# A change to a kernel

A Trainium2 kernel in raw Bass. Each change is traced through the code before it is run; then its result is given, and at the end why.

## The inputs

From the reference program:

~~~python
kernel_name = 'mk_macaron_d1_jaxref_r8_3c3bdf'
~~~

The reference program's inputs, by name, type and shape:

~~~text
L0_attn_x: float32 [1, 1024, 256]
L0_attn_Wq: float32 [256, 256]
L0_attn_bq: float32 [256]
L0_attn_Wk: float32 [256, 64]
L0_attn_bk: float32 [64]
L0_attn_Wv: float32 [256, 64]
L0_attn_bv: float32 [64]
L0_attn_Wo: float32 [256, 256]
L0_attn_bo: float32 [256]
L0_ffn_gate_w: float32 [16, 256]
L0_ffn_sgate_w: float32 [1, 256]
L0_ffn_w13: float32 [16, 352, 256]
L0_ffn_w2: float32 [16, 256, 176]
L0_ffn_shared_gate_up_w: float32 [1408, 256]
L0_ffn_shared_down_w: float32 [256, 704]
~~~

## The kernel

This version passes the check below. Parts that the changes do not touch are left out, as marked.

~~~python
import concourse.bass as bass
from concourse import mybir
from contextlib import ExitStack
F32, F16, BF16, I32 = mybir.dt.float32, mybir.dt.float16, mybir.dt.bfloat16, mybir.dt.int32
ALU, ACT, AX = mybir.AluOpType, mybir.ActivationFunctionType, mybir.AxisListType
P = 128
T, D = 1024, 256
TT = T // P
KC = D // P
NE, FE, FS = 16, 176, 704
TOPK = 4
FEXP = NE * FE
MX = FEXP // P
MT = -(-(FEXP + FS) // P)
FR = FEXP + FS - (MT - 1) * P
assert 2 * FR == P
NS = MT - MX
NX = T * 4 // P + NE - 1
FB = FE - P
WGU = 2 * KC * FE
WE_N = 2 * WGU + 4 * D
# ... lines 22 to 27 stand in the diff
NC = 2
CH = T // NC
TPC = TT // NC
NH, NKV, HD = 32, 8, 8
GQ = NH // NKV
QW, KW = NH * HD, NKV * HD
QKV = QW + 2 * KW
ROW = 32
GLO = P // ROW
GHI = NKV // GLO
EPS = 1e-5
WS = 64.0
NEG = -1.0e30
SCALE = HD ** -0.5
RING = 3
ORDER = (2, 3, 7, 6, 5, 4, 1, 0)
# ... lines 44 to 67 left out
    n, last = 0, None
# ... lines 69 to 82 left out
        kind, t = e[0], e[1]
# ... lines 84 to 114 left out
    free, done, ring, events, at = [0.0] * 4, {}, [0.0] * RING, [], [0] * 4
    def start(e):
        ops, after = work(e)
# ... lines 118 to 134 left out
        for engine, cost in work(e)[0]:
# ... lines 136 to 148 left out
    jobs = [("S", s) for s in range(NS)]
# ... lines 150 to 160 left out
def build(nc, x_in, w_in, gate_in, qkvo_in, bias_in, rope_in, ident_in, mask_in, out):
    ctx = ExitStack()
    with ctx:
        def sb(name, shape, dt):
            return ctx.enter_context(nc.sbuf_tensor(name, shape, dt))
        def sem(name):
# ... lines 167 to 174 stand in the diff
        W_ex = sb("W_ex", [P, NE, WE_N], F16)
        gate_f = sb("gate_f", [P, KC, NG], F32)
        gate_h = sb("gate_h", [P, 2, KC, NG], F16)
        qkvo_h = sb("qkvo_h", [P, 2, KC, QKV + D], F16)
        bias = sb("bias", [P, QKV + D], F32)
        rope = sb("rope", [P, 2, TT, HD], F32)
        ident = sb("ident", [P, P], F32)
# ... lines 182 to 192 stand in the diff
        xgT = R2[:, 0:512].bitcast(F16).rearrange("p (s n) -> p s n", s=2)
        hTe = R2[:, 512:896].bitcast(F16).rearrange("p (s n) -> p s n", s=2)
        h_hl = R2[:, 896:1280].bitcast(F16).rearrange("p (s a n) -> p s a n", s=2, a=2)
        sg_e = R2[:, 1280:1632].rearrange("p (s n) -> p s n", s=2)
        h_e = R2[:, 1632:1984].rearrange("p (s n) -> p s n", s=2)
# ... lines 198 to 213 stand in the diff
        vals = sb("vals", [P, TT, NKV, 32], F32)
        qkv = sb("qkv", [P, 2, QKV], F32)
        rot_a = sb("rot_a", [P, 2, QW + KW], F32)
        maskf = rot_a[:, 0, 0:2 * P].rearrange("p (a n) -> p a n", a=2)
        rot_b = sb("rot_b", [P, 2, QW + KW], F32)
# ... lines 219 to 231 stand in the diff
        tab_e = o_tok[0:1, 32:80].bitcast(I32)
        tab_r = o_tok[0:1, 80:128].bitcast(I32)
# ... lines 234 to 243 left out
        den = sb("den", [P, TT, 2], F32)
        rden = sb("rden", [P, TT, 2], F32)
# ... lines 246 to 259 stand in the diff
        s_w = [sem(f"s_w{i}") for i in range(NST)]
        s_dve = sem("s_dve")
        s_pool = sem("s_pool")
        s_iota = sem("s_iota")
        s_whi = sem("s_whi")
        s_wlo = sem("s_wlo")
# ... lines 266 to 277 left out
        s_sel = sem("s_sel")
        s_rank = sem("s_rank")
# ... lines 280 to 286 stand in the diff
        s_sg = [sem(f"s_sg{c}") for c in range(NC)]
        s_v = [sem(f"s_v{c}") for c in range(NC)]
# ... lines 289 to 291 left out
        s_shared = sem("s_shared")
        s_xg = [sem(f"s_xg{i}") for i in range(8)]
# ... lines 294 to 298 left out
        s_hhie = sem("s_hhie")
        s_hloe = sem("s_hloe")
# ... lines 301 to 309 stand in the diff
        s_ready = sem("s_ready")
        s_xb = sem("s_xb")
# ... lines 312 to 326 left out
        NK = TT * TOPK
        jobs = staging_jobs()
# ... lines 329 to 333 left out
        x_bank, gu_bank, h_bank, y_bank = bank[2:4], bank[0:2], bank[4:6], bank[6:8]
        def filled(eng, e):
            eng.wait_ge(s_fill[turn[e] % RING], turn[e] // RING + 1)
            return ring_bank[turn[e] % RING]
        def taken(eng, e):
# ... lines 339 to 344 stand in the diff
            kind, i = jobs[j]
            src = stage[:, j % NST, :]
# ... lines 347 to 350 left out
            if kind == "P":
                out = []
                for half in range(2):
                    tile = src[:, half * 2 * D:(half + 1) * 2 * D].rearrange("p (u k n) -> p k u n", u=2, k=KC)
                    for e, f, c, n in expert_spans(i + half):
                        to = W_ex[:, e, part * WGU:(part + 1) * WGU].rearrange("p (k u f) -> p k u f", k=KC, u=2)
                        out += [(to[:, k, :, f:f + n], tile[:, k, :, c:c + n]) for k in range(KC)]
                return out
            rows, off = (P, OFF_A) if kind == "A" else (64 + FB, OFF_B)
            return [(W_ex[0:rows, NG_E * i:NG_E * (i + 1), off + part * D:off + (part + 1) * D],
                     src[0:rows].rearrange("p (e n) -> p e n", e=NG_E))]
        def jobs_of_position(s, c):
            counts = (1, 1, 2, 2, 2, 2, 2, 2, 3, 3, 3, 3)
            first = 1 + sum(counts[:2 * s + c])
# ... lines 365 to 393 stand in the diff
                    sp.wait_ge(s_pad, 16 * NE * (f + 1))
# ... lines 395 to 419 stand in the diff
                if t == TPC - 1:
# ... lines 421 to 443 stand in the diff
                nc.gpsimd.iota(e_row[:], pattern=[[CAP, NE]], base=1, channel_multiplier=0,
                               allow_small_or_imprecise_dtypes=True)
                nc.gpsimd.iota(step128[:], pattern=[[P, TT]], base=0, channel_multiplier=0,
# ... lines 447 to 470 stand in the diff
                for t in range(TT):
# ... lines 472 to 495 stand in the diff
                taken(pool, ("pj", t))
                if t >= 2:
# ... lines 498 to 500 left out
                nc.gpsimd.tensor_tensor(ra.rearrange("p (h d) -> p h d", d=HD),
                                        qkv[:, t % 2, 0:QW + KW].rearrange("p (h d) -> p h d", d=HD),
                                        cos, ALU.mult).then_inc(s_pool, 1)
                pool.wait_ge(s_pool, 3 + t)
                pool.wait_ge(s_swap, t + 1)
                nc.gpsimd.tensor_tensor(ra, ra, rot_b[:, t % 2], ALU.add).then_inc(s_rot, 1)
            pool.wait_ge(s_xn, 2 * TT)
            for t in range(TT):
# ... lines 509 to 516 stand in the diff
                act.wait_ge(s_w[j % NST], 16 * loads_up_to(j))
                parts = job_parts(j, 0)
# ... lines 519 to 524 stand in the diff
                    half = slice(h * TPC, h * TPC + tiles)
                    nc.scalar.activation(sd[:, half], mv[:, half, 1], ACT.Sqrt).then_inc(s_sd, 1)
                def high_part(t):
                    act.wait_ge(s_xn, r * TT + t + 1)
                    nc.scalar.activation(x_hl[:, t, 0, :], xn[:, t, :], ACT.Copy).then_inc(s_xh, 1)
                def evacuate(t):
                    act.wait_ge(s_xps, r * TT + t + 1)
                    ps = bank[t % 4][:, 0:256].bitcast(F16).rearrange("p (a k n) -> p a k n", a=2, k=KC)
                    nc.scalar.activation(xT[:, :, :, t * P:(t + 1) * P], ps, ACT.Copy).then_inc(s_xT, 1)
# ... lines 534 to 560 left out
            def tokens_out(n):
# ... lines 562 to 564 left out
                nc.scalar.activation(xgT[:, n % 2, :], x_bank[n % 2][:, 0:256].bitcast(F16),
                                     ACT.Copy).then_inc(s_xgT, 1)
            def silu_expert(n):
# ... lines 568 to 570 left out
                nc.scalar.activation(sg_e[:, n % 2, :], gu_bank[n % 2][:, 0:FE], ACT.Silu,
                                     scale=1.0 / WS).then_inc(s_sge, 1)
            def high_expert(n):
                act.wait_ge(s_he, n + 1)
# ... lines 575 to 585 stand in the diff
                for s in range(NS):
                    for c in range(NC):
# ... lines 588 to 592 left out
                for s in range(-1, NX + 2):
                    n = f * NX + s
                    if s + 1 < NX:
# ... lines 596 to 603 stand in the diff
            ffn(0)
            layer_norm(1)
            for e in events:
                kind, t = e[0], e[1]
                if kind == "sp":
                    act.wait_ge(s_rot, t + 1)
                    if t == 0:
                        act.wait_ge(s_ready, 2)
# ... lines 612 to 615 left out
                    nc.scalar.activation(kaug[:, t].rearrange("p h (a d) -> p h a d", d=HD)[:, :, 0:2, :],
                                         k.to_broadcast([P, NKV, 2, HD]), ACT.Copy).then_inc(s_qkhi, 1)
                elif kind == "kx":
                    ps = filled(act, e)[:, 0:P].bitcast(F16).rearrange("p (a n) -> p a n", a=GHI)
                    for g in range(GLO):
                        rows = slice(ROW * g, ROW * (g + 1))
# ... lines 622 to 629 stand in the diff
                elif kind == "q2":
                    ps = filled(act, e)[:, 0:GQ * P // 2].bitcast(F16)
                    nc.scalar.activation(qT2[:, t % 4].rearrange("p a n -> p (a n)"), ps,
                                         ACT.Copy).then_inc(free_of(e), 1)
# ... lines 634 to 658 left out
        def _(dve):
            chain = [0]
            def link(ins):
                chain[0] += 1
                ins.then_inc(s_dve, 1)
                dve.wait_ge(s_dve, chain[0])
            def layer_norm(r):
                def statistics(h):
                    tiles = range(h * TPC, (h + 1) * TPC) if r < 2 else ORDER[-2:]
                    for t in tiles:
# ... lines 669 to 675 stand in the diff
                    link(ins)
                    for t in tiles:
# ... lines 678 to 680 left out
                    nc.vector.tensor_scalar(var, var, EPS, None, ALU.add).then_inc(s_var, 1)
                def normalise(t):
                    if t == 0 or (t == TPC and r < 2):
                        h = t // TPC
                        dve.wait_ge(s_sd, 2 * r + h + 1)
                        half = slice(t, t + TPC if r < 2 else TT)
# ... lines 687 to 689 left out
                def low_part(t):
                    dve.wait_ge(s_xh, r * TT + t + 1)
                    nc.vector.tensor_tensor(x_hl[:, t, 1, :], xn[:, t, :], x_hl[:, t, 0, :],
                                            ALU.subtract).then_inc(s_xl[1], 1)
                statistics(0)
                if r == 0:
                    dve.wait_ge(s_const, N_CONST)
                    nc.vector.tensor_copy(ident16[:], ident[:]).then_inc(s_ident, 1)
# ... lines 698 to 704 stand in the diff
                    normalise(t)
                    if t > TPC:
                        low_part(t - 1)
                low_part(TT - 1)
            def router(f):
# ... lines 710 to 726 left out
                link(nc.vector.memset(top[:, :, TOPK:8], -1.0))
                for t in range(TT):
# ... lines 729 to 735 stand in the diff
                link(nc.vector.scalar_tensor_tensor(out=keys, in0=rest[:, :, 0:NE], scalar=0.0, in1=keys,
                                                    op0=ALU.is_lt, op1=ALU.mult))
            def slots(f):
                dve.wait_ge(s_rank, f + 1)
                ins = nc.vector.tensor_copy(rank, bank[7][:, 0:(TT + 1) * NE])
                ins.then_inc(s_rank_read, 1)
                dve.wait_ge(s_rank_read, f + 1)
                if f == 0:
                    dve.wait_ge(s_iota, 1)
                chosen(key, e_row[:])
                for t in range(TT):
                    ins = nc.vector.max(key8[:, t, :], key[:, t, :])
                link(ins)
                nc.vector.tensor_scalar(slot[:], key8[:, :, 0:TOPK], -1.0, None, ALU.add).then_inc(s_slot, 1)
            def tables(f):
                count = rank[:, TT * NE:(TT + 1) * NE]
                link(nc.vector.tensor_tensor(over, count.unsqueeze(2).to_broadcast([P, NE, TT]),
                                             step128[:].unsqueeze(1).to_broadcast([P, NE, TT]), ALU.is_gt))
# ... lines 754 to 792 stand in the diff
                    ins = nc.vector.scalar_tensor_tensor(out=to, in0=src, scalar=WS, in1=hi, op0=ALU.mult,
                                                         op1=ALU.subtract)
                ins.then_inc(s_wlo, 1)
            def gated(f, s, c):
                n, rows = f * NS + s, FR if s == NS - 1 else P
# ... lines 798 to 803 left out
            def low(f, s, c):
                n, rows = f * NS + s, FR if s == NS - 1 else P
# ... lines 806 to 814 left out
            def gated_expert(n):
# ... lines 816 to 818 left out
                nc.vector.scalar_tensor_tensor(out=h_e[:, n % 2, :], in0=gu_bank[n % 2][:, FE:2 * FE], scalar=1.0 / WS,
                                               in1=sg_e[:, n % 2, :], op0=ALU.mult, op1=ALU.mult).then_inc(s_he, 1)
            def hidden_out(n):
                dve.wait_ge(s_hp, n + 1)
                if n >= 2:
                    dve.wait_ge(s_ye, n - 1)
                nc.vector.tensor_copy(hTe[:, n % 2, :], h_bank[n % 2][:, 0:192].bitcast(F16)).then_inc(s_hTe, 1)
            def low_expert(n):
# ... lines 827 to 880 stand in the diff
            nc.vector.scalar_tensor_tensor(out=gate_h[:, 1], in0=gate_f[:], scalar=WS, in1=gate_h[:, 0],
# ... lines 882 to 888 stand in the diff
                if kind == "va":
# ... lines 890 to 895 left out
                elif kind == "pj":
                    ps = filled(dve, e)
# ... lines 898 to 955 left out
                elif kind == "f2a":
                    dve.wait_ge(s_ohi, t + 1)
                    nc.vector.tensor_tensor(o_hl[:, 1], o_tok[:], o_hl[:, 0], ALU.subtract).then_inc(s_olo, 1)
                elif kind == "f3":
                    ps = filled(dve, e)
                    t = ORDER[t]
                    dve.wait_ge(s_xb, t + 1)
                    nc.vector.scalar_tensor_tensor(out=x_res[:, t, :], in0=ps[:, 0:D], scalar=1.0 / WS,
                                                   in1=x_res[:, t, :], op0=ALU.mult,
# ... lines 965 to 971 stand in the diff
                n = 0
# ... lines 973 to 978 left out
            def layer_norm(r, tiles=range(TT)):
                for t in tiles:
# ... lines 981 to 983 left out
                    ps = bank[t % 4][:, 0:256].bitcast(F16)
# ... lines 985 to 1002 left out
            def down(f, s, c):
                rows = FR if s == NS - 1 else P
# ... lines 1005 to 1011 left out
            def tokens(n):
                pe.wait_ge(s_xg[n % 8], 16 * (n // 8 + 1))
                if n >= 2:
# ... lines 1015 to 1021 stand in the diff
                if f == 0 and s < NE and s % NG_E == 0:
                    pe.wait_ge(s_wlo, group_jobs[s // NG_E])
# ... lines 1024 to 1032 left out
            def hidden(n):
# ... lines 1034 to 1036 left out
                ps = h_bank[n % 2][:, 0:192].bitcast(F16)
# ... lines 1038 to 1042 left out
                ins.then_inc(s_hp, 1)
            def expert_down(f, s, e):
# ... lines 1045 to 1051 stand in the diff
                o, h = y_bank[n % 2][:, 0:D], hTe[:, n % 2, :]
                nc.tensor.matmul(o, h[:, 0:P], rows(0, OFF_A), start=True, stop=False)
# ... lines 1054 to 1056 left out
                nc.tensor.matmul(o, h[0:FB, 2 * P:3 * P], rows(1, OFF_B, FB), start=False,
                                 stop=True).then_inc(s_ye, 1)
# ... lines 1059 to 1249 left out
    after = np.triu(np.full((P, P), NEG, f32), 1)
# ... lines 1251 to 1259 left out
~~~

## The check

Each version is built for the chip and then run in the instruction-level simulator with its race detector on. The run must end, and the outputs must be finite and agree with the reference within bounds. A version can fail by a data race, a semaphore race, a deadlock, NaN or inf, wrong values, a read of memory that it has not written, or a refusal by the build. The simulator fills memory that was never written with NaN and refuses most reads of bytes that still belong to an earlier tile.

## Change 1, to the kernel above

~~~diff
--- before.py
+++ after.py
@@ -22,6 +22,7 @@
 OFF_A, OFF_B = 2 * WGU, 2 * WGU + 2 * D
 NST = 4
 CAP = T + P
+XR = D + NE + 2
 NG_E = 4
 WC = 3 * D
 NG = NE + 1
@@ -167,8 +168,9 @@
             return ctx.enter_context(nc.semaphore(name))
         psum = ctx.enter_context(nc.psum_tensor("psum", [P, 8 * 512], F32))
         bank = [psum[:, 512 * i:512 * (i + 1)] for i in range(8)]
-        xg_dram = nc.dram_tensor("xg_dram", (NE * CAP, 2 * D), F16).ap()
-        y_dram = [nc.dram_tensor(f"y_dram{f}", (NX * P, D), F32).ap() for f in range(2)]
+        xg_dram = nc.dram_tensor("xg_dram", (NE * CAP + P, XR), F32).ap()
+        pad_dram = nc.dram_tensor("pad_dram", (P, XR), F32).ap()
+        acc_dram = [[nc.dram_tensor(f"acc_dram{f}{a}", (T + P, D), F32).ap() for a in range(2)] for f in range(2)]
         x_res = sb("x_res", [P, TT, D], F32)
         xT = sb("xT", [P, 2, KC, T], F16)
         W_sh = sb("W_sh", [P, 2, NS, WC], F16)
@@ -182,11 +184,15 @@
         ident16 = sb("ident16", [P, P], F16)
         identb = sb("identb", [P, P], BF16)
         maskb = sb("maskb", [P, 2, P], BF16)
-        R1 = sb("R1", [P, 4096], F32)
+        R1 = sb("R1", [P, 2048 + TT * XR], F32)
         R2 = sb("R2", [P, 4096], F32)
         xn = R1[:, 0:2048].rearrange("p (t d) -> p t d", t=TT)
-        x_hl = R1[:, 2048:4096].bitcast(F16).rearrange("p (t a d) -> p t a d", t=TT, a=2)
-        xg = R1[:, 2048:4096].bitcast(F16).rearrange("p (s n) -> p s n", s=8)
+        row_f = R1[:, 2048:2048 + TT * XR].rearrange("p (t n) -> p t n", t=TT)
+        row_i = R1[:, 2048:2048 + TT * XR].bitcast(I32).rearrange("p (t n) -> p t n", t=TT)
+        row_h = R1[:, 2048:2048 + TT * XR].bitcast(F16).rearrange("p (t n) -> p t n", t=TT)
+        x_hl = row_h[:, :, 0:2 * D].rearrange("p t (a d) -> p t a d", a=2)
+        cf = row_f[:, :, D:D + NE]
+        token = row_i[:, :, D + NE:XR]
         v = R1[:, 0:2048].rearrange("p (s c n) -> p s c n", s=2, c=NC)
         hT = R2[:, 0:2048].bitcast(F16).rearrange("p (a s n) -> p a s n", a=2, s=2)
         sg = R2[:, 2048:3072].rearrange("p (c n) -> p c n", c=NC)
@@ -198,16 +204,15 @@
         y_sb = R2[:, 2048:3072].rearrange("p (s n) -> p s n", s=4)
         rank = R2[:, 3072:3216]
         key = R2[:, 3216:3344].rearrange("p (t e) -> p t e", t=TT)
-        ykey = R2[:, 3344:3472].rearrange("p (t e) -> p t e", t=TT)
         key8 = R2[:, 3472:3536].rearrange("p (t k) -> p t k", t=TT)
-        ykey8 = R2[:, 3536:3600].rearrange("p (t k) -> p t k", t=TT)
         sel = R2[:, 3600:3672].bitcast(F16).rearrange("p (t e) -> p t e", t=TT + 1)
         over = R2[:, 3672:3800].rearrange("p (e j) -> p e j", j=TT)
         tiles_e = R2[:, 3800:3816]
         ends = R2[:, 3816:3832]
         starts = R2[:, 3832:3848]
         qaug = R2[:, :].bitcast(F16).rearrange("p (t h r) -> p t h r", t=TT, r=ROW)
-        prob = R1[:, :].rearrange("p (s g n) -> p s g n", s=2, g=GLO)
+        acc = R2[:, :].rearrange("p (a t d) -> p a t d", a=2, t=TT)
+        prob = R1[:, 0:4096].rearrange("p (s g n) -> p s g n", s=2, g=GLO)
         kT = sb("kT", [P, NKV, T], F16)
         stage = kT[:, :, :].rearrange("p g n -> p (g n)").bitcast(F32).rearrange("p (s n) -> p s n", s=NST)
         kaug = sb("kaug", [P, TT, NKV, ROW], F16)
@@ -219,13 +224,15 @@
         qTs = sb("qTs", [P, 2 * GHI * GQ * P + 4 * GQ * P], F16)
         qT1 = qTs[:, 0:2048].rearrange("p (s a n) -> p s a n", s=2, a=GHI * GQ)
         qT2 = qTs[:, 2048:4096].rearrange("p (s j n) -> p s j n", s=4, j=GQ)
-        y_got = qTs[:, :].bitcast(F32).rearrange("p (s n) -> p s n", s=8)
+        past = qTs[:, 0:2 * (NX + 1) * NE].bitcast(F32).rearrange("p (i e) -> p i e", e=NE)
+        begun = qTs[:, 2 * (NX + 1) * NE:4 * (NX + 1) * NE].bitcast(F32).rearrange("p (i e) -> p i e", e=NE)
+        pad_f = qkv[:, :, :].rearrange("p a n -> p (a n)")[:, 0:XR]
+        zeros = rot_b[:, 0, 0:D]
         m_part = sb("m_part", [P, NH, 2], F32)
         m_row = sb("m_row", [P, UH], F32)
         oT = sb("oT", [P, 2, 512], F32)
-        same = oT[:, 0, :].rearrange("p (t k e) -> p t k e", t=TT, k=TOPK)
-        past = oT[0:1, :, :].rearrange("p a n -> p (a n)")[:, 0:(NX + 1) * NE].rearrange("p (i e) -> p i e", e=NE)
-        tab_f = oT[0:1, 1, 256:512].rearrange("p (a n) -> p a n", a=4)
+        whose = oT[:, :, :].rearrange("p a n -> p (a n)")[:, 0:(NX + 1) * NE].rearrange("p (i e) -> p i e", e=NE)
+        tab_f = oT[0:1, 1, 256:496].rearrange("p (a n) -> p a n", a=5)
         o_rs = sb("o_rs", [P, 2, GQ, GLO], F32)
         o_tok = sb("o_tok", [P, D], F32)
         slot = o_tok[:, 0:32].bitcast(I32).rearrange("p (t k) -> p t k", t=TT)
@@ -246,14 +253,13 @@
         pr = sb("pr", [P, TT, NE + TOPK], F32)
         top = sb("top", [P, TT, 8], F32)
         rest = sb("rest", [P, TT, NE + TOPK], F32)
-        cf = sb("cf", [P, TT, NE], F32)
-        y_row = sb("y_row", [P, TT, TOPK], I32)
-        ck = sb("ck", [P, TT, TOPK], F32)
+        coef = sb("coef", [P, 4], F32)
+        coef_of = sb("coef_of", [P, NE], F32)
         ones = sb("ones", [P, P], F16)
         below = sb("below", [P, P], F16)
         e_row = sb("e_row", [P, NE], F32)
         step128 = sb("step128", [P, TT], F32)
-        index = sb("index", [1, NX + 1], F32)
+        index = sb("index", [P, NX + 1], F32)
         s_x = [sem(f"s_x{t}") for t in range(TT)]
         s_const = sem("s_const")
         s_late = sem("s_late")
@@ -280,7 +286,11 @@
         s_rank_read = sem("s_rank_read")
         s_slot = sem("s_slot")
         s_tab = sem("s_tab")
-        s_y_row = sem("s_y_row")
+        s_pad_src = sem("s_pad_src")
+        s_pad_rows = sem("s_pad_rows")
+        s_zero = sem("s_zero")
+        s_token = sem("s_token")
+        s_coef = sem("s_coef")
         s_scat = sem("s_scat")
         s_pad = sem("s_pad")
         s_gu = [sem(f"s_gu{c}") for c in range(NC)]
@@ -301,9 +311,9 @@
         s_hp = sem("s_hp")
         s_hTe = sem("s_hTe")
         s_ye = sem("s_ye")
-        s_ysb = [sem(f"s_ysb{i}") for i in range(2)]
-        s_yst = [sem(f"s_yst{i}") for i in range(4)]
-        s_got = [sem(f"s_got{i}") for i in range(8)]
+        s_ysb = sem("s_ysb")
+        s_add = [sem(f"s_add{i}") for i in range(2)]
+        s_acc = [sem(f"s_acc{h}") for h in range(2)]
         s_comb = sem("s_comb")
         s_ident = sem("s_ident")
         s_out = sem("s_out")
@@ -339,6 +349,8 @@
             eng.wait_ge(s_free[turn[e] % RING], turn[e] // RING + 1)
         def free_of(e):
             return s_free[turn[e] % RING]
+        def adds_up_to(n):
+            return 16 * (n // 2 + 1)
         def loads_up_to(j):
             return sum(2 if jobs[i][0] == "B" else 1 for i in range(j % NST, j + 1, NST))
         def job_parts(j, part):
@@ -365,29 +377,27 @@
             return range(first, first + counts[2 * s + c])
         group_jobs = [max(j for j, job in enumerate(jobs) if job == ("B", g)) + 1 for g in range(NE // NG_E)]
         block = ctx.enter_context(nc.Block())
+        w_rows = w_in.rearrange("m p n -> (m p) n")[:, 2 * D:3 * D]
+        def load_job(eng, j):
+            kind, i = jobs[j]
+            to, done = stage[:, j % NST, :], s_w[j % NST]
+            if kind == "S":
+                eng.dma_start(to[:, 0:WC], w_in[MX + i]).then_inc(done, 16)
+            elif kind == "Q":
+                eng.dma_start(to[:, 0:QKV + D], qkvo_in[:, i, :]).then_inc(done, 16)
+            elif kind == "P":
+                eng.dma_start(to.rearrange("p (m n) -> p m n", m=2),
+                              w_in[i:i + 2, :, 0:2 * D].rearrange("m p n -> p m n")).then_inc(done, 16)
+            else:
+                rows = w_rows[NG_E * i * FE:NG_E * (i + 1) * FE, :].rearrange("(e f) n -> f e n", e=NG_E)
+                to = to.rearrange("p (e n) -> p e n", e=NG_E)
+                if kind == "A":
+                    eng.dma_start(to, rows[0:P]).then_inc(done, 16)
+                else:
+                    eng.dma_start(to[0:FB], rows[P:FE]).then_inc(done, 16)
+                    eng.dma_start(to[64:64 + FB], rows[P:FE]).then_inc(done, 16)
         @block.sync
         def _(sp):
-            w_rows = w_in.rearrange("m p n -> (m p) n")[:, 2 * D:3 * D]
-            def load_job(j):
-                if j >= NST:
-                    sp.wait_ge(s_wlo, j - NST + 1)
-                kind, i = jobs[j]
-                to, done = stage[:, j % NST, :], s_w[j % NST]
-                if kind == "S":
-                    sp.dma_start(to[:, 0:WC], w_in[MX + i]).then_inc(done, 16)
-                elif kind == "Q":
-                    sp.dma_start(to[:, 0:QKV + D], qkvo_in[:, i, :]).then_inc(done, 16)
-                elif kind == "P":
-                    sp.dma_start(to.rearrange("p (m n) -> p m n", m=2),
-                                 w_in[i:i + 2, :, 0:2 * D].rearrange("m p n -> p m n")).then_inc(done, 16)
-                else:
-                    rows = w_rows[NG_E * i * FE:NG_E * (i + 1) * FE, :].rearrange("(e f) n -> f e n", e=NG_E)
-                    to = to.rearrange("p (e n) -> p e n", e=NG_E)
-                    if kind == "A":
-                        sp.dma_start(to, rows[0:P]).then_inc(done, 16)
-                    else:
-                        sp.dma_start(to[0:FB], rows[P:FE]).then_inc(done, 16)
-                        sp.dma_start(to[64:64 + FB], rows[P:FE]).then_inc(done, 16)
             def load_tokens(f, s):
                 n = f * NX + s
                 if s == 0:
@@ -395,25 +405,22 @@
                     sp.wait_ge(s_scat, 16 * NK * (f + 1))
                 if n >= 8:
                     sp.wait_ge(s_xgp, n - 7)
-                r = sp.value_load(tab_r[0:1, s:s + 1], min_val=0, max_val=NE * CAP - P)
-                sp.dma_start(xg[:, n % 8, :], xg_dram[bass.ds(r, P), :]).then_inc(s_xg[n % 8], 16)
+                    sp.wait_ge(s_add[n % 2], adds_up_to(n - 8))
+                r = sp.value_load(tab_r[0:1, s:s + 1], min_val=0, max_val=NE * CAP)
+                sp.dma_start(row_f[:, n % 8, :], xg_dram[bass.ds(r, P), :]).then_inc(s_xg[n % 8], 16)
             def fill_pads(f):
                 sp.wait_ge(s_tab, f + 1)
+                sp.wait_ge(s_pad_rows, 32)
                 for e in range(NE):
                     r = sp.value_load(tab_p[0:1, e:e + 1], min_val=0, max_val=NE * CAP - P)
-                    sp.dma_start(xg_dram[bass.ds(r, P), :],
-                                 x_hl[:, 0].rearrange("p a d -> p (a d)")).then_inc(s_pad, 16)
-            def store_result(f, s):
-                n = f * NX + s
-                sp.wait_ge(s_ysb[n % 2], n // 2 + 1)
-                sp.dma_start(y_dram[f][s * P:(s + 1) * P, :], y_sb[:, n % 4, :]).then_inc(s_yst[n % 4], 16)
-            def experts(f):
-                for s in range(4):
-                    load_tokens(f, s)
-                for s in range(NX):
-                    if s + 4 < NX:
-                        load_tokens(f, s + 4)
-                    store_result(f, s)
+                    sp.dma_start(xg_dram[bass.ds(r, P), :], pad_dram).then_inc(s_pad, 16)
+            def load_sums(f):
+                for n in (f * NX + NX - 2, f * NX + NX - 1):
+                    sp.wait_ge(s_add[n % 2], adds_up_to(n))
+                for h in range(2):
+                    for a in range(2):
+                        rows = acc_dram[f][a][h * CH:(h + 1) * CH, :].rearrange("(t p) d -> p t d", p=P)
+                        sp.dma_start(acc[:, a, h * TPC:(h + 1) * TPC, :], rows).then_inc(s_acc[h], 16)
             xv = x_in.rearrange("(t p) d -> t p d", p=P)
             for t in range(TT):
                 sp.dma_start(x_res[:, t, :], xv[t]).then_inc(s_x[t], 16)
@@ -421,23 +428,32 @@
                     sp.dma_start(ident[:], ident_in).then_inc(s_const, 16)
                     sp.dma_start(gate_f[:], gate_in).then_inc(s_const, 16)
                 if t >= TT - 2:
-                    load_job(t - TT + 2)
+                    load_job(sp, t - TT + 2)
             for j in range(2, NST):
-                load_job(j)
+                load_job(sp, j)
             sp.dma_start(maskf, mask_in).then_inc(s_late, 16)
             sp.dma_start(bias[:], bias_in).then_inc(s_late, 16)
             sp.dma_start(rope[:], rope_in).then_inc(s_late, 16)
-            for j in range(NST, len(jobs)):
-                load_job(j)
+            sp.wait_ge(s_pad_src, 2)
+            sp.dma_start(pad_dram, pad_f).then_inc(s_pad_rows, 16)
+            sp.dma_start(xg_dram[NE * CAP:NE * CAP + P, :], pad_f).then_inc(s_pad_rows, 16)
             fill_pads(0)
-            experts(0)
-            fill_pads(1)
-            experts(1)
+            for f in range(2):
+                for a in range(2):
+                    sp.dma_start(acc_dram[f][a].rearrange("(t p) d -> p t d", p=P),
+                                 zeros.unsqueeze(1).to_broadcast([P, TT + 1, D])).then_inc(s_zero, 16)
             ov = out.rearrange("(t p) d -> p t d", p=P)
-            for t in range(TT):
-                sp.wait_ge(s_comb, NK + TOPK * (t + 1))
-                sp.dma_start(ov[:, t, :], x_res[:, t, :]).then_inc(s_out, 16)
-            sp.wait_ge(s_out, 16 * TT)
+            for f in range(2):
+                if f:
+                    fill_pads(f)
+                for s in range(NX):
+                    load_tokens(f, s)
+                load_sums(f)
+            for h in range(2):
+                half = slice(h * TPC, (h + 1) * TPC)
+                sp.wait_ge(s_comb, 2 + h + 1)
+                sp.dma_start(ov[:, half, :], x_res[:, half, :]).then_inc(s_out, 16)
+            sp.wait_ge(s_out, 32)
         @block.gpsimd
         def _(pool):
             def constants():
@@ -447,24 +463,37 @@
                                allow_small_or_imprecise_dtypes=True)
                 nc.gpsimd.iota(index[:], pattern=[[1, NX + 1]], base=0, channel_multiplier=0,
                                allow_small_or_imprecise_dtypes=True)
-                nc.gpsimd.memset(ones[:], 1.0).then_inc(s_pool, 1)
+                nc.gpsimd.memset(ones[:], 1.0)
+                nc.gpsimd.memset(zeros, 0.0)
+                nc.gpsimd.memset(pad_f, 0.0).then_inc(s_pool, 1)
                 pool.wait_ge(s_pool, 1)
+                nc.gpsimd.iota(pad_f[:, D + NE:XR].bitcast(I32), pattern=[[0, XR - D - NE]], base=T,
+                               channel_multiplier=1).then_inc(s_pad_src, 2)
                 nc.gpsimd.affine_select(out=below[:], in_=ones[:], pattern=[[1, P]], compare_op=ALU.is_gt, fill=0.0,
                                         base=0, channel_multiplier=-1).then_inc(s_iota, 1)
-            def attention_tiles():
-                pool.wait_ge(s_wlo, len(jobs))
-                nc.gpsimd.memset(kT[:, :, :].rearrange("p g n -> p (g n)").bitcast(F32), 0.0)
-                nc.gpsimd.memset(kaug[:], 0.0)
-                nc.gpsimd.memset(vals[:], 0.0).then_inc(s_pool, 1)
-                pool.wait_ge(s_pool, 2)
-                nc.gpsimd.memset(kaug[:, :, :, 24:26], 1.0)
-                nc.gpsimd.memset(vals[:, :, :, HD:HD + 1], 1.0).then_inc(s_ready, 1)
+            def attention_tiles(s):
+                if s == 14:
+                    pool.wait_ge(s_wlo, len(jobs))
+                    nc.gpsimd.memset(kT[:, 0:NKV // 2, :].rearrange("p g n -> p (g n)").bitcast(F32), 0.0)
+                elif s == 18:
+                    nc.gpsimd.memset(kT[:, NKV // 2:NKV, :].rearrange("p g n -> p (g n)").bitcast(F32), 0.0)
+                elif s == 22:
+                    nc.gpsimd.memset(kaug[:], 0.0)
+                    nc.gpsimd.memset(vals[:], 0.0).then_inc(s_pool, 1)
+                elif s == 26:
+                    pool.wait_ge(s_pool, 2)
+                    nc.gpsimd.memset(kaug[:, :, :, 24:26], 1.0)
+                    nc.gpsimd.memset(vals[:, :, :, HD:HD + 1], 1.0).then_inc(s_ready, 1)
+            def token_numbers():
+                nc.gpsimd.iota(token, pattern=[[P, TT], [0, XR - D - NE]], base=0,
+                               channel_multiplier=1).then_inc(s_token, 1)
             def low_parts(r):
                 for t in range(TPC):
                     pool.wait_ge(s_xh, r * TT + t + 1)
                     nc.gpsimd.tensor_tensor(x_hl[:, t, 1, :], xn[:, t, :], x_hl[:, t, 0, :],
                                             ALU.subtract).then_inc(s_xl[0], 1)
             def scatter(f):
+                pool.wait_ge(s_token, f + 1)
                 pool.wait_ge(s_slot, f + 1)
                 pool.wait_ge(s_xl[0], (2 * f + 1) * TPC)
                 pool.wait_ge(s_xl[1], (2 * f + 1) * TPC)
@@ -472,24 +501,25 @@
                     for k in range(TOPK):
                         nc.gpsimd.indirect_dma_start(
                             xg_dram, bass.IndirectOffsetOnAxis(ap=slot[:, t, k:k + 1], axis=0),
-                            x_hl[:, t].rearrange("p a d -> p (a d)"), None).then_inc(s_scat, 16)
-            def gather(f):
-                pool.wait_ge(s_y_row, f + 1)
-                for i in range(4):
-                    last = max(n for n in range((f + 1) * NX) if n % 4 == i)
-                    pool.wait_ge(s_yst[i], 16 * (last // 4 + 1))
-                for j in range(NK):
-                    if j >= 8:
-                        pool.wait_ge(s_comb, f * NK + j - 7)
-                    nc.gpsimd.indirect_dma_start(
-                        y_got[:, j % 8, :], None, y_dram[f],
-                        bass.IndirectOffsetOnAxis(ap=y_row[:, j // TOPK, j % TOPK:j % TOPK + 1], axis=0)
-                    ).then_inc(s_got[j % 8], 16)
+                            row_f[:, t, :], None).then_inc(s_scat, 16)
+            def add_up(f, s):
+                n = f * NX + s
+                pool.wait_ge(s_ysb, n + 1)
+                if s == 0 and f == 0:
+                    pool.wait_ge(s_zero, 64)
+                if n >= 2:
+                    pool.wait_ge(s_add[n % 2], adds_up_to(n - 2))
+                nc.gpsimd.indirect_dma_start(
+                    acc_dram[f][n % 2], bass.IndirectOffsetOnAxis(ap=row_i[:, n % 8, D + NE:D + NE + 1], axis=0),
+                    y_sb[:, n % 4, :], None, compute_op=ALU.add).then_inc(s_add[n % 2], 16)
             constants()
+            token_numbers()
             low_parts(0)
             scatter(0)
-            attention_tiles()
-            gather(0)
+            for s in range(NX):
+                add_up(0, s)
+                attention_tiles(s)
+            pool.wait_ge(s_comb, 2)
             nc.gpsimd.memset(qaug[:, :, :, 24:32], 0.0).then_inc(s_ready, 1)
             low_parts(1)
             for t in range(TT):
@@ -509,8 +539,10 @@
                 nc.gpsimd.tensor_tensor(x_res[:, t, :], x_res[:, t, :], bias[:, QKV:QKV + D],
                                         ALU.add).then_inc(s_xb, 1)
             low_parts(2)
+            token_numbers()
             scatter(1)
-            gather(1)
+            for s in range(NX):
+                add_up(1, s)
         @block.scalar
         def _(act):
             def weights_high(j):
@@ -519,6 +551,9 @@
                 for to, src in parts:
                     ins = nc.scalar.activation(to, src, ACT.Copy, scale=WS)
                 ins.then_inc(s_whi, 1)
+                if j >= 1 and j + NST - 1 < len(jobs):
+                    act.wait_ge(s_wlo, j)
+                    load_job(act, j + NST - 1)
             def layer_norm(r):
                 def deviation(h, tiles=TPC):
                     act.wait_ge(s_var, 2 * r + h + 1)
@@ -575,11 +610,6 @@
                 if n >= 2:
                     act.wait_ge(s_hp, n - 1)
                 nc.scalar.activation(h_hl[:, n % 2, 0, 0:FE], h_e[:, n % 2, :], ACT.Copy).then_inc(s_hhie, 1)
-            def result_out(n):
-                act.wait_ge(s_ye, n + 1)
-                if n >= 4:
-                    act.wait_ge(s_yst[n % 4], 16 * (n // 4))
-                nc.scalar.activation(y_sb[:, n % 4, :], y_bank[n % 2][:, 0:D], ACT.Copy).then_inc(s_ysb[n % 2], 1)
             def ffn(f):
                 act.wait_ge(s_d, f + 1)
                 nc.scalar.activation(ex[:], lg[:], ACT.Exp).then_inc(s_ex, 1)
@@ -596,8 +626,6 @@
                         tokens_out(n + 1)
                     if 0 <= s < NX:
                         silu_expert(n)
-                    if s >= 2 and n % 2:
-                        result_out(n - 2)
                     if 0 <= s < NX:
                         high_expert(n)
             layer_norm(0)
@@ -622,8 +650,6 @@
                         ins = nc.scalar.activation(kT[rows, g:NKV:GLO, t * P:(t + 1) * P], ps[rows], ACT.Copy)
                     ins.then_inc(free_of(e), 1)
                 elif kind == "q1":
-                    if t == 0:
-                        act.wait_ge(s_comb, TT * TOPK)
                     ps = filled(act, e)
                     nc.scalar.activation(qT1[:, t % 2].rearrange("p a n -> p (a n)"), ps.bitcast(F16),
                                          ACT.Copy).then_inc(free_of(e), 1)
@@ -669,7 +695,7 @@
                         if r == 0:
                             dve.wait_ge(s_x[t], 16)
                         elif r == 1:
-                            dve.wait_ge(s_comb, TOPK * (t + 1))
+                            dve.wait_ge(s_comb, h + 1)
                         else:
                             taken(dve, ("f3", ORDER.index(t)))
                         ins = nc.vector.bn_stats(st[:, t, :], x_res[:, t, :])
@@ -698,7 +724,7 @@
                 for t in range(TPC):
                     normalise(t)
                 if r == 1:
-                    combine(0, range(TPC, TT))
+                    combine(0, 1)
                 if r < 2:
                     statistics(1)
                 for t in range(TPC, TT):
@@ -729,7 +755,12 @@
                     ins = nc.vector.match_replace(out=rest[:, t, :], in_to_replace=top[:, t, :],
                                                   in_values=pr[:, t, :], imm_value=-1.0)
                 link(ins)
-                nc.vector.tensor_scalar(sel[:, 0:TT, :], rest[:, :, 0:NE], 0.0, None, ALU.is_lt).then_inc(s_sel, 1)
+                ins = nc.vector.tensor_scalar(sel[:, 0:TT, :], rest[:, :, 0:NE], 0.0, None, ALU.is_lt)
+                ins.then_inc(s_sel, 1)
+                dve.wait_ge(s_sel, f + 1)
+                nc.vector.scalar_tensor_tensor(out=cf, in0=sel[:, 0:TT, :], scalar=0.5 / WS, in1=pr[:, :, 0:NE],
+                                               op0=ALU.mult, op1=ALU.mult)
+                link(nc.vector.tensor_scalar(rden[:, :, 1], rden[:, :, 1], 0.5 / WS, None, ALU.mult))
             def chosen(keys, offset):
                 at = rank[:, 0:TT * NE].rearrange("p (t e) -> p t e", t=TT)
                 link(nc.vector.tensor_tensor(keys, at, offset.unsqueeze(1).to_broadcast([P, TT, NE]), ALU.add))
@@ -754,39 +785,27 @@
                 link(nc.vector.tensor_reduce(tiles_e, over, axis=AX.X, op=ALU.add))
                 link(nc.vector.tensor_scalar(tiles_e, tiles_e, 1.0, None, ALU.max))
                 link(nc.vector.tensor_tensor_scan(ends, ones[:, 0:NE], tiles_e, 0.0, ALU.mult, ALU.add))
-                link(nc.vector.tensor_tensor(past, index[:].unsqueeze(2).to_broadcast([1, NX + 1, NE]),
-                                             ends[0:1].unsqueeze(1).to_broadcast([1, NX + 1, NE]), ALU.is_ge))
                 nx = NX + 1
-                link(nc.vector.tensor_reduce(tab_f[:, 0, 0:nx], past, axis=AX.X, op=ALU.add))
-                link(nc.vector.tensor_tensor(past, past, tiles_e[0:1].unsqueeze(1).to_broadcast([1, nx, NE]),
+                numbers = index[:].unsqueeze(2).to_broadcast([P, nx, NE])
+                nc.vector.tensor_tensor(past, numbers, ends.unsqueeze(1).to_broadcast([P, nx, NE]), ALU.is_ge)
+                link(nc.vector.tensor_tensor(starts, ends, tiles_e, ALU.subtract))
+                link(nc.vector.tensor_tensor(begun, numbers, starts.unsqueeze(1).to_broadcast([P, nx, NE]), ALU.is_ge))
+                nc.vector.tensor_tensor(whose, begun, past, ALU.subtract)
+                link(nc.vector.tensor_reduce(tab_f[:, 0, 0:nx], past[0:1], axis=AX.X, op=ALU.add))
+                link(nc.vector.tensor_tensor(past[0:1], past[0:1], tiles_e[0:1].unsqueeze(1).to_broadcast([1, nx, NE]),
                                              ALU.mult))
-                nc.vector.tensor_reduce(tab_f[:, 1, 0:nx], past, axis=AX.X, op=ALU.add)
+                nc.vector.tensor_reduce(tab_f[:, 1, 0:nx], past[0:1], axis=AX.X, op=ALU.add)
+                nc.vector.tensor_copy(tab_f[:, 4, 0:nx], tab_f[:, 0, 0:nx])
                 link(nc.vector.tensor_scalar(tab_f[:, 0, 0:nx], tab_f[:, 0, 0:nx], NE - 1.0, None, ALU.min))
                 nc.vector.tensor_copy(tab_e, tab_f[:, 0, 0:nx])
-                link(nc.vector.tensor_tensor(tab_f[:, 1, 0:nx], index[:], tab_f[:, 1, 0:nx], ALU.subtract))
-                link(nc.vector.tensor_scalar(tab_f[:, 2, 0:nx], index[:], ends[0:1, NE - 1:NE], float(P),
+                link(nc.vector.tensor_tensor(tab_f[:, 1, 0:nx], index[0:1], tab_f[:, 1, 0:nx], ALU.subtract))
+                link(nc.vector.tensor_scalar(tab_f[:, 2, 0:nx], index[0:1], ends[0:1, NE - 1:NE], float(P),
                                              ALU.is_lt, ALU.mult))
                 link(nc.vector.tensor_tensor(tab_f[:, 1, 0:nx], tab_f[:, 1, 0:nx], tab_f[:, 2, 0:nx], ALU.mult))
                 link(nc.vector.tensor_scalar(tab_f[:, 3, 0:NE], e_row[0:1], -1.0, None, ALU.add))
                 nc.vector.tensor_tensor(tab_p, tab_f[:, 3, 0:NE], count[0:1], ALU.add)
-                nc.vector.scalar_tensor_tensor(out=tab_r, in0=tab_f[:, 0, 0:nx], scalar=float(CAP),
+                nc.vector.scalar_tensor_tensor(out=tab_r, in0=tab_f[:, 4, 0:nx], scalar=float(CAP),
                                                in1=tab_f[:, 1, 0:nx], op0=ALU.mult, op1=ALU.add).then_inc(s_tab, 1)
-                link(nc.vector.tensor_tensor(starts, ends, tiles_e, ALU.subtract))
-                link(nc.vector.tensor_scalar(starts, starts, float(P), 1.0, ALU.mult, ALU.add))
-                chosen(ykey, starts)
-                for t in range(TT):
-                    ins = nc.vector.max(ykey8[:, t, :], ykey[:, t, :])
-                link(ins)
-                nc.vector.tensor_scalar(y_row[:], ykey8[:, :, 0:TOPK], -1.0, None, ALU.add).then_inc(s_y_row, 1)
-                dve.wait_ge(s_tab, f + 1)
-                nc.vector.tensor_scalar(cf[:], pr[:, :, 0:NE], 0.5 / WS, None, ALU.mult)
-                link(nc.vector.tensor_tensor(same, key.unsqueeze(2).to_broadcast([P, TT, TOPK, NE]),
-                                             key8[:, :, 0:TOPK].unsqueeze(3).to_broadcast([P, TT, TOPK, NE]),
-                                             ALU.is_equal))
-                link(nc.vector.tensor_tensor(same, same, cf[:].unsqueeze(2).to_broadcast([P, TT, TOPK, NE]),
-                                             ALU.mult))
-                nc.vector.tensor_reduce(ck[:], same, axis=AX.X, op=ALU.add)
-                link(nc.vector.tensor_scalar(rden[:, :, 1], rden[:, :, 1], 0.5 / WS, None, ALU.mult))
             def weights_low(j):
                 dve.wait_ge(s_whi, j + 1)
                 for (to, src), (hi, _) in zip(job_parts(j, 1), job_parts(j, 0)):
@@ -827,54 +846,58 @@
                 dve.wait_ge(s_hhie, n + 1)
                 nc.vector.tensor_tensor(h_hl[:, n % 2, 1, 0:FE], h_e[:, n % 2, :], h_hl[:, n % 2, 0, 0:FE],
                                         ALU.subtract).then_inc(s_hloe, 1)
+            def coefficient(f, s):
+                n = f * NX + s
+                dve.wait_ge(s_xg[n % 8], 16 * (n // 8 + 1))
+                nc.vector.scalar_tensor_tensor(out=coef_of[:], in0=row_f[:, n % 8, D:D + NE], scalar=1.0,
+                                               in1=whose[:, s, :], op0=ALU.mult, op1=ALU.mult,
+                                               accum_out=coef[:, n % 4:n % 4 + 1]).then_inc(s_coef, 1)
             def result_out(n):
                 dve.wait_ge(s_ye, n + 1)
+                dve.wait_ge(s_coef, n + 1)
                 if n >= 4:
-                    dve.wait_ge(s_yst[n % 4], 16 * (n // 4))
-                nc.vector.tensor_copy(y_sb[:, n % 4, :], y_bank[n % 2][:, 0:D]).then_inc(s_ysb[n % 2], 1)
-            def combine(f, tiles):
-                for t in tiles:
-                    for k in range(TOPK):
-                        j = t * TOPK + k
-                        uses = sum(1 for i in range(f * NK + j + 1) if i % 8 == j % 8)
-                        dve.wait_ge(s_got[j % 8], 16 * uses)
-                        if k:
-                            dve.wait_ge(s_comb, f * NK + j)
-                        else:
-                            dve.wait_ge(s_shared, f * TT + t + 1)
-                        nc.vector.scalar_tensor_tensor(out=x_res[:, t, :], in0=y_got[:, j % 8, :],
-                                                       scalar=ck[:, t, k:k + 1], in1=x_res[:, t, :], op0=ALU.mult,
-                                                       op1=ALU.add).then_inc(s_comb, 1)
+                    dve.wait_ge(s_add[n % 2], adds_up_to(n - 4))
+                nc.vector.tensor_scalar(y_sb[:, n % 4, :], y_bank[n % 2][:, 0:D], coef[:, n % 4:n % 4 + 1], None,
+                                        ALU.mult).then_inc(s_ysb, 1)
+            def combine(f, h):
+                half = slice(h * TPC, (h + 1) * TPC)
+                dve.wait_ge(s_acc[h], 32 * (f + 1))
+                link(nc.vector.tensor_tensor(x_res[:, half, :], x_res[:, half, :], acc[:, 0, half, :], ALU.add))
+                nc.vector.tensor_tensor(x_res[:, half, :], x_res[:, half, :], acc[:, 1, half, :],
+                                        ALU.add).then_inc(s_comb, 1)
             def ffn(f):
                 router(f)
                 for s in range(NS):
                     for c in range(NC):
                         gated(f, s, c)
+                        if (s, c) == (0, 0):
+                            slots(f)
                         if f == 0:
                             for j in jobs_of_position(s, c):
                                 weights_low(j)
                         low(f, s, c)
                     if s == 0:
-                        slots(f)
+                        tables(f)
                     if s == 1:
-                        tables(f)
                         if f == 0:
                             dve.wait_ge(s_late, N_LATE)
                             nc.vector.tensor_copy(identb[:], ident[:])
                             nc.vector.tensor_copy(maskb[:], maskf)
                 for t in range(TT):
                     shared_out(f, t)
+                dve.wait_ge(s_shared, (f + 1) * TT)
                 link(nc.vector.memset(h_hl[:, :, :, FE:192], 0.0))
                 for s in range(NX + 2):
                     n = f * NX + s
                     if s < NX:
+                        coefficient(f, s)
                         gated_expert(n)
                     if 1 <= s < NX + 1:
                         hidden_out(n - 1)
-                    if s >= 2 and n % 2 == 0:
-                        result_out(n - 2)
                     if s < NX:
                         low_expert(n)
+                    if s >= 2:
+                        result_out(n - 2)
             nc.vector.memset(pr[:, :, NE:NE + TOPK], -1.0)
             layer_norm(0)
             dve.wait_ge(s_ghi, 1)
@@ -882,7 +905,7 @@
                                            op0=ALU.mult, op1=ALU.subtract).then_inc(s_glo, 1)
             weights_low(0)
             ffn(0)
-            combine(0, range(TPC))
+            combine(0, 0)
             layer_norm(1)
             for e in events:
                 kind, t = e[0], e[1]
@@ -965,7 +988,8 @@
                                                    op1=ALU.add).then_inc(free_of(e), 1)
             layer_norm(2)
             ffn(1)
-            combine(1, range(TT))
+            combine(1, 0)
+            combine(1, 1)
         @block.tensor
         def _(pe):
             def split_product(o, stat, mov, k_parts, first=True, last=True, **kw):
@@ -1015,7 +1039,7 @@
                     pe.wait_ge(s_xgT, n - 1)
                 ps = x_bank[n % 2][:, 0:256].bitcast(F16)
                 for q in range(2 * KC):
-                    ins = nc.tensor.transpose(ps[:, q * P:(q + 1) * P], xg[:, n % 8, q * P:(q + 1) * P], ident16[:])
+                    ins = nc.tensor.transpose(ps[:, q * P:(q + 1) * P], row_h[:, n % 8, q * P:(q + 1) * P], ident16[:])
                 ins.then_inc(s_xgp, 1)
             def expert_gate_up(f, s, e):
                 n = f * NX + s
@@ -1045,7 +1069,7 @@
                 n = f * NX + s
                 pe.wait_ge(s_hTe, n + 1)
                 if n >= 2:
-                    pe.wait_ge(s_ysb[n % 2], n // 2)
+                    pe.wait_ge(s_ysb, n - 1)
                 def rows(part, off, parts=P):
                     at = off + part * D
                     return W_ex[0:parts, bass.ds(e, 1), at:at + D].rearrange("p o n -> p (o n)")
~~~

### Trace

1. Hunks in order.
- XR = 256+16+2 = 274. `xg_dram` becomes F32 (NE*CAP+P, XR); `pad_dram` and four `acc_dram` are added.
- R1 grows to 2048+8*274 = 4240 words. Rows carry x_hl, cf and token.
- `acc` covers R2, `past`/`begun` sit in qTs, `whose` in oT, `pad_f` in qkv, `zeros` in rot_b.
- `coef` and `coef_of` are added; `index` spans 128 partitions. Semaphores are swapped to s_pad_src, s_pad_rows, s_zero, s_token, s_coef, s_ysb, s_add, s_acc.
- `load_job` is shared; ACT loads jobs 4 onward. SP loads rows up to eight ahead, then the sums.
- Pool adds results to DRAM by token and splits the attention memsets.
- ACT loses `result_out` and the s_comb wait in q1.
- DVE: cf and rden scaling move into `router`, `slots` moves into position (0,0), `tables` moves after s=0, `coefficient` is new, and `result_out` and `combine` are rewritten.
- PE reads `row_h` and waits `s_ysb, n - 1`.

2. Shapes. NX = 32+15 = 47, nx = 48, and 48*16 = 768 words. `past` takes F16 elements 0:1536 of qTs and `begun` 1536:3072, within 4096. `whose` takes oT words 0:768, and `tab_f` takes 768:1008 (5*48 = 240), so they are disjoint. `acc` is 2*8*256 = 4096 words, exactly R2. `pad_f` needs 274 of 768 words. Per partition R1 adds 576 bytes and coef/coef_of add 80, while cf, y_row and ck free 768. Space shrinks.

3. Can the weight loads overwrite live staging? ACT after `weights_high(j)` runs `act.wait_ge(s_wlo, j)` and loads j+3. At j=1 it loads job 4 into slot 0, whose last user is job 0; s_wlo ≥ 1 says its low part is done, and that part had waited for s_whi. A middle trip, j=5, loads job 8 into slot 0 after job 4. SP covers 0..3, so no job is skipped or loaded twice. The destination slot closes.

4. Can that wait deadlock? Position (1,0) has jobs 3 and 4. After high(4) ACT waits for low(3), which DVE issues after `gated(0,1,0)`. This needs ACT's silu before its weight jobs. ACT lines 588 to 592 are left out, so that order is not printed. The visible DVE order is gated, weights, low; the mirrored ACT order would be harmless. This remains a residual risk.

5. Can `slots` in position (0,0) stall? It waits `s_rank, f + 1`. PE needs `s_sel`, which router raises before gated(0,0). If PE's rank matmul stood behind down(0,0), it would wait for low(0,0), now behind slots. That PE order is left out too. With rank ahead of the first down product it finishes. No printed line shows a cycle.

6. Table arithmetic. `past` is unlinked, but the linked `starts` after it on the same queue completes later. `begun` reads the linked starts; `whose` reads the linked begun. The later multiply writes only past[0:1], after a linked reduce that follows `whose`. In program order the copy to tab_f row 4 reads row 0 before the clamp rewrites it. Row 4 is itself read only after several links. An unused slot has past = 16 for every expert, giving row 16*CAP+0 and whose = 1-1 = 0. A used slot has exactly one expert with begun 1 and past 0.

7. Are all row bytes initialised? x_hl fills words 0:256, cf 256:272 and token 272:274. Scatter waits s_token, s_slot (behind cf on DVE) and both s_xl. Pads: pad_f is zeroed, `s_pool ≥ 1` is waited, then iota writes T+p, and SP waits s_pad_src 2, which that single increment of 2 reaches. The builder's view of a 2 is not stated; nothing printed forbids it. s_pad_rows 32 precedes the pad copies. The extra P rows of xg_dram are filled, and the dynamic base may reach NE*CAP, ending at exactly NE*CAP+P.

8. Scatter-add indices. The Trainium skill's DMA page requires unique indices within one DMA and no accumulate in flight beside another access of the same bytes. Tokens of one expert are distinct; pads carry T..T+127 from the first pad row and a tile takes a prefix of them, so they are distinct and below T+P. Between DMAs, tile n uses acc n%2 and waits for `adds_up_to(n - 2)`: n=2 waits 16, n=46 waits 16*23 = 368, and n=47 (f=1) waits n=45's 368. Both same-parity completions and the first use (s_zero 64 = 4*16) are covered.

9. Row slots. The load of n=8 into slot 0 waits s_xgp ≥ 1 (PE transposes of tile 0) and s_add[0] ≥ 16. The add of tile 0 followed s_ysb, after coefficient 0, so the DVE reader and the index reader are both finished. At n=46 it waits s_xgp ≥ 39 and the add of 38. The first eight loads overwrite x_hl; they wait s_scat, and the scatters followed slots and hence PE's rank product, whose place after the transposes is unprinted but follows from the router needing xT.

10. Result buffers. `result_out(n)` waits s_ye, s_coef ≥ n+1 and, for n ≥ 4, the add of n-4, so y_sb[n%4] is free. PE's third product waits s_ysb ≥ 1, which is tile 0 evacuated from bank 6; the last, n=93, waits 92, tile 91. Does placing it after `low_expert` make a cycle? Down(n-2) needs hidden_out(n-2), issued an iteration earlier. No new dependence appears. `coef_of` is overwritten only by DVE itself, and between two such writes DVE's `low_expert(n)` waits s_hhie, which ACT raises after its wait on s_he from `gated_expert(n)`. The tensor_scalar has one PSUM input and an SBUF pointer scalar, which is legal.

11. Does load_sums hit live R2? It waits for adds of n=45 and 46: s_add[1] ≥ 368 and s_add[0] ≥ 384. The last result chain covers PE reads of hTe, and the earlier h_hl and xgT reads precede it. DRAM reads follow all accumulates. `combine` waits 32*(f+1) on s_acc[h], and its second add waits on the linked first. Shared writes of x_res are covered by `s_shared, (f + 1) * TT`.

12. Attention aliases. qaug is memset after s_comb ≥ 2, so both halves of acc are consumed. q1 writes qTs without the s_comb wait; past/begun were last touched by DVE in tables(0), long before the s_rot chain. whose was last read by coefficient(0,46), before DVE's attention work. zeros and pad_f are read by DMAs whose semaphores reach DVE through s_zero→s_add→s_acc and s_pad_rows→s_xg. `s_pool` still reads 2 before the rope's 3+t. kT is cleared at s=14 after all jobs.

13. Second pass. token_numbers follows low_parts(2), whose s_xh waits come after all f3 work, so prob is dead. cf is rewritten by router(1) afterwards. s_token ≥ 2 guards scatter. Final outputs wait s_comb 3 and 4, matching two combines per pass, and layer_norm(1) waits 1 and 2. Scaling rden in router precedes shared_out, and sel*pr*0.5/WS equals the old coefficient.

14. Weighing. No printed line gives a fault. The riskiest new access is the accumulating DMA into `acc_dram[f][n % 2]`, closed by `pool.wait_ge(s_add[n % 2], adds_up_to(n - 2))` and the T+p pad tokens. The remaining doubt is the unprinted ACT and PE orders behind steps 4 and 5, which would give a deadlock. The forecast is a pass.

Verdict before the run: it passes the check (chance of passing: 77 in 100).

### Result

The version passed the check. It also gave the right result on a Trainium2 chip.

## Why change 1 passed

A near version failed with a data race:

~~~text
RaceCondition: Single-core race (core 0)
READ(R1) without proper synchronization with prior op WRITE(R1) which is Pool instruction #137, but this READ is only synchronized with Pool instructions through #136. The current op is SDMA packets on SWDGE queue 0 (qPoolDynamic) engines 0,1,2,3,4,5,6,7,8,9,10,11,12,13,14,15 (#79 on engine 0).
Prior Instruction I-2471 :  PL Iota out=[dt.int32@R1_set+2320:[[4240, 128], [274, 8], [1, 2]]] pattern=[[128, 8], [0, 2]] base=0 channel_multiplier=1 
[cut]
~~~

From that version to this one:

~~~diff
--- before.py
+++ after.py
@@ -290,4 +290,5 @@
         s_pad_rows = sem("s_pad_rows")
         s_zero = sem("s_zero")
+        s_token = sem("s_token")
         s_coef = sem("s_coef")
         s_scat = sem("s_scat")
@@ -486,5 +487,5 @@
             def token_numbers():
                 nc.gpsimd.iota(token, pattern=[[P, TT], [0, XR - D - NE]], base=0,
-                               channel_multiplier=1)
+                               channel_multiplier=1).then_inc(s_token, 1)
             def low_parts(r):
                 for t in range(TPC):
@@ -493,4 +494,5 @@
                                             ALU.subtract).then_inc(s_xl[0], 1)
             def scatter(f):
+                pool.wait_ge(s_token, f + 1)
                 pool.wait_ge(s_slot, f + 1)
                 pool.wait_ge(s_xl[0], (2 * f + 1) * TPC)
~~~

The row tile is assembled by three engines, ACT, DVE and Pool, and then read by DMA. Pool's `nc.gpsimd.iota(token, ...)` writes two words of each row, and `scatter` sends all of `row_f[:, t, :]` through `indirect_dma_start`.

Pool issues both, but issue order does not show that the iota has landed. The Trainium skill's GPSIMD page says completion gates whatever waits on the instruction's semaphore. The message applies the same rule: the READ is synchronized only through Pool #136, while the iota is #137.

In the near version the iota had no increment. The second pass runs `low_parts(2)`, `token_numbers()`, `scatter(1)`. The `s_xl[0]` increments come from instructions before the iota, and `s_slot` and `s_xl[1]` come from DVE. None covers it. The reported read is likely the first scatter of that pass: queue entry #79 fits 32 scatters plus 47 adds before it, counted from 0. In the first pass the iota precedes `low_parts(0)`, whose increments follow it; the message does not name that pass.

`.then_inc(s_token, 1)` with `pool.wait_ge(s_token, f + 1)` closes it: 1 for the first pass, 2 for the second. The accumulates need their own order, which `pool.wait_ge(s_add[n % 2], adds_up_to(n - 2))` gives within each `acc_dram` half. A version without that wait is not run.

The trace in hindsight. The forecast was right. Steps 7 and 13 close the place where the near version raced: step 7 lists `s_token` among the scatter's waits, and step 13 says "s_token ≥ 2 guards scatter". Step 14 ranks the accumulating DMA as riskiest instead; its wait also holds (368 at both n=46 and n=47, recounted). Two details are misstated, with no effect on the conclusions: in step 6 an unused slot has `past` = 1 for every expert and only the sum is 16, and in step 12 only the first half of `kT` is cleared at s=14, the second at s=18. 

Steps 4 and 5 rested on left-out ACT and PE orders, and step 9 partly on an unprinted PE order. The pass settles that those orders make no deadlock or reported race in this version. It also settles step 7's doubt about one increment of 2 on `s_pad_src`: the build accepts it. The chip result was right as well.

To carry over. When a Pool compute instruction newly writes part of a tile that a Pool-issued DMA reads, check in every pass that the DMA waits on a semaphore raised by that write or by one shown to complete after it, or comes after an explicit drain of Pool behind that write; an increment from an earlier instruction does not cover it.
